# A change to a kernel

A Trainium2 kernel in raw Bass. Each change is traced through the code before it is run; then its result is given, and at the end why.

## The inputs

From the reference program:

~~~python
kernel_name = 'mk_xattn_ffn_d1_seqx_r4_08d96b'
~~~

The reference program's inputs, by name, type and shape:

~~~text
x: float32 [16, 256, 256]
ctx_1024: float32 [16, 256, 256]
L0_xattn_w_q: float32 [256, 256]
L0_xattn_w_k: float32 [256, 256]
L0_xattn_w_v: float32 [256, 256]
L0_xattn_w_o: float32 [256, 256]
L0_ffn_q_node_w: float32 [15, 256]
L0_ffn_q_node_b: float32 [15]
L0_ffn_q_w1: float32 [16, 256, 64]
L0_ffn_q_b1: float32 [16, 64]
L0_ffn_q_w2: float32 [16, 64, 256]
L0_ffn_q_b2: float32 [16, 256]
L0_ffn_k_node_w: float32 [15, 256]
L0_ffn_k_node_b: float32 [15]
L0_ffn_k_w1: float32 [16, 256, 64]
L0_ffn_k_b1: float32 [16, 64]
L0_ffn_k_w2: float32 [16, 64, 256]
L0_ffn_k_b2: float32 [16, 256]
L0_ffn_v_node_w: float32 [15, 256]
L0_ffn_v_node_b: float32 [15]
L0_ffn_v_w1: float32 [16, 256, 64]
L0_ffn_v_b1: float32 [16, 64]
L0_ffn_v_w2: float32 [16, 64, 256]
L0_ffn_v_b2: float32 [16, 256]
~~~

## The kernel

This version passes the check below. Parts that the changes do not touch are left out, as marked.

~~~python
from contextlib import ExitStack
import concourse.bass as bass
import numpy as np
from concourse import mybir
FP, BF, FR, I32 = mybir.dt.float32, mybir.dt.bfloat16, mybir.dt.float32r, mybir.dt.int32
ALU, ACT, AX = mybir.AluOpType, mybir.ActivationFunctionType, mybir.AxisListType
P = 128
NB, S, D = 16, 256, 256
T = S // P
C = D // P
NH = 16
DK = D // NH
HQ = 32 // DK
PARTS = 4
KS = PARTS * DK
KM = KS + 2
TREES, LEAVES, NODES, HID = 3, 16, 15, 64
TL = TREES * LEAVES
RUN = P
NTOK = NB * S
BLOCKS = (NTOK - LEAVES) // RUN + LEAVES
BLOCKS += -BLOCKS % 8
ROWS = BLOCKS * RUN
EPS = 1e-5
NEG = -3.0e38
SC = DK ** -0.5
SC2 = D ** -0.5
PAIRS = NH // 2
STACKS = 4
QP, KP = 3, 2
UNLOADS = 16 * (QP + KP)
LAG = 3
RING = 3
NAL = 25
PIECES = 4
FIRST = 8
U = 4
UP = 4
XB = 8
QB = XB // 2
PAIRB = BLOCKS // 2
QUADB = BLOCKS // 4
W2, B1 = C * HID, C * HID + D
WROW = B1 + 1
def build(nc, x, ctxT, wqT, wkT, wvT, woT, nodeT, nodeb, leafw1, leafw2, out):
    ctx = ExitStack()
    scope = ExitStack()
    with ctx:
        def sb(name, shape, dt=FP, at=ctx):
            return at.enter_context(nc.sbuf_tensor(name, shape, dt))
        def sem(name):
            return ctx.enter_context(nc.semaphore(name))
        def sems(name, n=2):
            return [sem(f"{name}{i}") for i in range(n)]
        xs_dram = [nc.dram_tensor(f"xs_dram{t}", [ROWS, D], FP, kind="Internal").ap() for t in range(TREES)]
        parts_dram = [nc.dram_tensor(f"parts_dram{i}", [2, C, QP, P, S], FP, kind="Internal").ap() for i in range(2)]
        ys_dram = [nc.dram_tensor(f"ys_dram{t}", [ROWS, D], FP, kind="Internal").ap() for t in range(TREES)]
        x1_dram = nc.dram_tensor("x1_dram", [NTOK, D], FP, kind="Internal").ap()
        ident = sb("ident", [P, P])
# ... lines 60 to 63 left out
        onesb = sb("onesb", [P, P], BF)
# ... lines 65 to 84 left out
        pairs = [ctx.enter_context(nc.psum_tensor(f"banks{i}", [P, 2, 512], FP)) for i in range(4)]
        banks = [pairs[i // 2][:, i % 2, :] for i in range(8)]
        def at(name, shape, dt=FP):
            return sb(name, shape, dt, scope)
# ... lines 89 to 105 left out
        mneg = [at(f"mneg{i}", [P, T, NH]) for i in range(2)]
# ... lines 107 to 126 left out
        xb = [sb(f"xb{i}", [P, 4, D]) for i in range(QB)]
# ... lines 128 to 149 left out
        zeroed_first, zeroed = sem("zeroed_first"), sems("zeroed")
# ... lines 151 to 160 left out
        unloaded = sems("unloaded")
# ... lines 162 to 165 left out
        owned_sb, leafcol_sb, leafdiag_sb, leaf_ps, leaves = (
            sem(n) for n in "owned_sb leafcol_sb leafdiag_sb leaf_ps leaves".split())
        scat = [sems(f"scat{t}_", RING) for t in range(TREES)]
        (xbT_ps, xbT_sb, h_ps, h_sb, y_ps, y_sb, w_cp, hT_one, hT_pad) = (
            sem(n) for n in "xbT_ps xbT_sb h_ps h_sb y_ps y_sb w_cp hT_one hT_pad".split())
        xb_in, y_out = sems("xb_in", QB), sems("y_out", QB)
        q_in, k_in = sem("q_in"), sem("k_in")
        v_in = sems("v_in", U)
        (tq_ps, qT_sb, tk_ps, kT_sb, s2_ps, m2_sb, mb2_sb, e2_sb, rs2_sb, pT_ps, pT_sb, o_ps,
         res_sb) = (sem(n) for n in ("tq_ps qT_sb tk_ps kT_sb s2_ps m2_sb mb2_sb e2_sb rs2_sb "
                                     "pT_ps pT_sb o_ps res_sb").split())
        x1r_in, r_out = sems("x1r_in", U), sems("r_out", U)
        def ge(eng, semaphore, value):
            if not isinstance(value, int) or value > 0:
                eng.wait_ge(semaphore, value)
        def apart(eng):
            eng.sem_inc(passed)
        def pipeline(step):
            for b in range(NB + 3):
                step(b, b // 2, b % 2)
        def zero_from(b):
            return 3 * (b + 2) if b <= 4 else 18 + 2 * (b - 4)
        def by_page(ap):
            return ap.rearrange("(s g) d -> s g d", g=BLOCKS)
        def al(m, k):
            return NAL * m + k
        def scattered(eng, tree, m):
            eng.wait_ge(scat[tree][m % RING], 16 * T * (m // RING + 1))
        def st_banks(b, p):
            return S_BANKS if b == NB - 1 and p % 2 == 1 else ST_BANKS
        def has(b, k):
            return 0 <= b + k < NB
        def upto(b, k):
            return min(b + k + 1, NB)
        def ge_edge(eng, semaphore, b, k):
            ge(eng, semaphore, upto(b, k))
        NCONST = 3
        WARM, FILL = 36, 6
        NALC = 11
        S_BANKS, ST_BANKS, W_BANKS, G6, G7 = pairs[0], pairs[1], banks[4:6], banks[6], banks[7]
        block = ctx.enter_context(nc.Block())
        @block.sync
        def _(sp):
            def load_x(b, s):
                ge(sp, xn_done, T * (b - 1))
                sp.dma_start(xt[s][:], x[bass.ds(b * S, S), :].rearrange("(t p) d -> p t d", p=P)).then_inc(x_in[s], 16)
            def load_c(b, s):
                ge(sp, v_ps, b - 1)
                sp.dma_start(ct[s][:], ctxT[bass.ds(b * D, D), :].rearrange("(c p) k -> p c k", p=P)).then_inc(c_in[s], 16)
            def load_xr(b, s):
                ge(sp, x1_sb, b - 1)
                sp.dma_start(xr[s][:], x[bass.ds(b * S, S), :].rearrange("(t p) d -> p t d", p=P)).then_inc(xr_in[s], 16)
            def unload(b, n, s, m):
                hi, lo, hi_sem, lo_sem = ((q_hi, q_lo, qh_sb, ql_sb), (k_hi, k_lo, kh_sb, kl_sb))[m]
                if m == 0:
                    for r in range(4):
                        ge(sp, stacked[r][s], 16 * STACKS * n)
                sp.wait_ge(hi_sem, b + 1)
                sp.wait_ge(lo_sem, b + 1)
                for r, part in enumerate((hi, lo, hi) if m == 0 else (hi, lo)):
                    sp.dma_start(parts_dram[s][m, :, r].rearrange("c p k -> p c k"), part[s][:].bitcast(FP)).then_inc(unloaded[s], 16)
            def stack(b, s, r, ms=(0, 1)):
                ge(sp, st_ps, PAIRS * (b - 2) + 2 * r + 2)
                c, par = r // HQ, r % HQ
                hs = slice(4 * r, 4 * r + 4)
                for m, full in enumerate((q4, k4)):
                    src = parts_dram[s][m, c].rearrange("r (d e n) k -> e (r d) (n k)", e=HQ, n=4)[par]
                    if m in ms:
                        for x in range(2):
                            first = x * DK if m == 0 else 0
                            sp.dma_start(full[s][2 * DK * x:2 * DK * (x + 1), hs, :].bitcast(FP).rearrange("p h k -> p (h k)"),
                                         src[first:first + 2 * DK, :]).then_inc(stacked[r][s], 16)
            def zero_pages(b):
                k = 3 if b <= 3 else 2
                done = zeroed_first if b <= 3 else zeroed[b % 2]
                for tree in range(TREES):
                    sp.dma_start(by_page(xs_dram[tree])[:, zero_from(b):zero_from(b + 1), :],
                                 zero[:, 0:k * D].rearrange("p (r d) -> p r d", d=D)).then_inc(done, 16)
            def load_table(t, k):
                ls = slice(k * LEAVES // PIECES, (k + 1) * LEAVES // PIECES)
                sp.dma_start(wl[t][:, ls, 0:W2], leafw1[t, :, ls, :]).then_inc(wt_late[t], 16)
                sp.dma_start(wl[t][0:HID + 1, ls, W2:WROW], leafw2[t, :, ls, :]).then_inc(wt_late[t], 16)
                sp.dma_start(wl[t][HID + 1:P, ls, W2:WROW],
                             zero[HID + 1:P, 0:WROW - W2].unsqueeze(1).to_broadcast([P - HID - 1, LEAVES // PIECES, WROW - W2])
                             ).then_inc(wt_late[t], 16)
            def first_weights(k):
                ls = slice(k * LEAVES // FIRST, (k + 1) * LEAVES // FIRST)
                sp.dma_start(wl0[:, ls, 0:W2], leafw1[0, :, ls, :]).then_inc(wt_late[0], 16)
                if k == 0:
                    sp.wait_ge(w_pad, 1)
                sp.dma_start(wl0[0:HID + 1, ls, W2:WROW], leafw2[0, :, ls, :]).then_inc(wt_late[0], 16)
            def step(b, n, u):
                if b == NB - 1:
                    sp.wait_ge(xn_done, T * NB)
                    sp.wait_ge(v_ps, NB)
                    for k in range(PIECES):
                        load_table(1, k)
                if b == NB:
                    sp.wait_ge(st_ps, PAIRS * (NB - 1))
                    for k in range(PIECES):
                        load_table(2, k)
                if b == NB - 1:
                    sp.wait_ge(ml_sb, b + 1)
                    sp.wait_ge(st_ps, PAIRS * (b - 1))
                    sp.dma_start(q4[u][KS + 1:KS + 2, :, :].bitcast(FP), m_lo[:].bitcast(FP)).then_inc(m_row, 16)
                if has(b, 3):
                    load_x(b + 3, 1 - u)
                if has(b, 1):
                    stack(b + 1, 1 - u, 2)
                if has(b, 1):
                    stack(b + 1, 1 - u, 3)
                if has(b, 2):
                    unload(b + 2, n + 1, u, 0)
                zero_pages(b)
                if has(b, -1):
                    load_xr(b - 1, 1 - u)
                if has(b, -2):
                    ge(sp, x1_sb, b - 1)
                    sp.dma_start(x1_dram[bass.ds((b - 2) * S, S), :].rearrange("(t p) d -> p t d", p=P),
                                 x1[u][:]).then_inc(x1_out[u], 16)
                if has(b, 2):
                    sp.wait_ge(unloaded[u], UNLOADS * (n + 1) + 16 * QP)
                    unload(b + 2, n + 1, u, 1)
                    stack(b + 2, u, 0, ms=(0,))
                    sp.wait_ge(unloaded[u], UNLOADS * (n + 2))
                    stack(b + 2, u, 0, ms=(1,))
                if has(b, 3):
                    load_c(b + 3, 1 - u)
                if has(b, 2):
                    stack(b + 2, u, 1)
                if 0 <= b - 4 < FIRST:
                    first_weights(b - 4)
            def ramp():
                for b in range(2):
                    load_x(b, b)
                    load_c(b, b)
                unload(0, 0, 0, 1)
                load_x(2, 0)
                sp.wait_ge(unloaded[0], 16 * KP)
                for r in range(2):
                    stack(0, 0, r, ms=(1,))
                unload(0, 0, 0, 0)
                unload(1, 0, 1, 1)
                for r in range(2, 4):
                    stack(0, 0, r, ms=(1,))
                sp.wait_ge(unloaded[0], UNLOADS)
                for r in range(4):
                    stack(0, 0, r, ms=(0,))
                sp.wait_ge(unloaded[1], 16 * KP)
                unload(1, 0, 1, 0)
                for r in range(2):
                    stack(1, 1, r, ms=(1,))
                load_c(2, 0)
                sp.wait_ge(unloaded[1], UNLOADS)
                for r in range(2):
                    stack(1, 1, r, ms=(0,))
                sp.wait_ge(consts, NCONST)
                for b in (-2, -1):
                    zero_pages(b)
            ramp()
            pipeline(step)
            for s in range(2):
                sp.wait_ge(x1_out[s], 16 * (NB // 2))
            def quad_rows(ap, q):
                return by_page(ap)[:, 4 * q:4 * q + 4, :]
            def load_quad(q):
                ge(sp, xbT_ps, 2 * (q - QB + 1))
                sp.dma_start(xb[q % QB][:], quad_rows(xs_dram[q // QUADB], q % QUADB)).then_inc(xb_in[q % QB], 16)
            def store_quad(q):
                sp.wait_ge(y_sb, 2 * (q + 1))
                sp.dma_start(quad_rows(ys_dram[q // QUADB], q % QUADB), yb[q % QB][:]).then_inc(y_out[q % QB], 16)
            sp.wait_ge(zeroed[0], 16 * TREES * 8)
            sp.wait_ge(zeroed[1], 16 * TREES * 7)
            for m in range(NB - RING, NB):
                scattered(sp, 0, m)
# ... lines 341 to 345 left out
            for g in range(TREES * PAIRB):
                if g % 2 == 1:
                    store_quad(g // 2)
                    if g // 2 + QB < TREES * QUADB:
                        load_quad(g // 2 + QB)
            def rows(ap, b):
                return ap[bass.ds(b * S, S), :].rearrange("(t p) d -> p t d", p=P)
            def load_x1r(i, u):
                b = i * U + u
                ge(sp, res_sb, T * (b - U + 1))
                sp.dma_start(x1r[u][:], rows(x1_dram, b)).then_inc(x1r_in[u], 16)
            def store_final(i, u):
                b = i * U + u
                sp.wait_ge(res_sb, T * (b + 1))
                sp.dma_start(rows(out, b), res[u][:]).then_inc(r_out[u], 16)
            sp.wait_ge(y_sb, TREES * PAIRB)
            for u in range(U):
                load_x1r(0, u)
# ... lines 364 to 372 left out
        def _(pe):
            mm = nc.tensor.matmul
            def project(ps, w, actT):
                for o in range(C):
                    for c in range(C):
                        last = mm(ps[:, o * S:o * S + S], w[:, c, o * P:o * P + P], actT(c),
                                  start=(c == 0), stop=(c == C - 1))
                return last
            def scores(b, n, u, j):
                if j % 2 == 0:
                    pe.wait_ge(stacked[j // 2][1 - u], 16 * STACKS * (n + 1 + u))
                ge(pe, max_sb, PAIRS * (b + 1) + j)
                for e in range(2):
                    t, ps, q, k = 2 * j + e, S_BANKS[:, e, :], q4[1 - u], k4[1 - u]
                    mm(ps[:, 0:S], q[0:KS, t, P:S], k[0:KS, t, :], start=True, stop=False)
                    mm(ps[:, S:S + P], q[0:KS, t, 0:P], k[0:KS, t, 0:P], start=False, stop=False)
                for e in range(2):
                    last = mm(S_BANKS[:, e, P:S + P], identb[:], mask2[:], start=False, stop=True)
                last.then_inc(s_ps, 1)
            def scores_T(b, u, p):
                if p == 0:
                    pe.wait_ge(m_row, 32 * (b + 1))
                    if b in (0, 1):
                        pe.wait_ge(k_ones, b + 1)
                if b < NB - 1 or p == 0:
                    ge(pe, exp_sb, PAIRS * b + p)
                elif p >= 2:
                    pe.wait_ge(exp_sb, PAIRS * b + p - 1)
                for e in range(2):
                    t, ps, q, k = 2 * p + e, st_banks(b, p)[:, e, :], q4[u], k4[u]
                    if b < NB - 1:
                        mm(ps[:, 0:S], k[0:KM, t, 0:P], q[0:KM, t, :], start=True, stop=True)
                        last = mm(ps[:, S:S + P], k[0:KM, t, P:S], q[0:KM, t, P:S], start=True, stop=True)
                    else:
                        mm(ps[:, 0:S], k[0:KM, t, 0:P], q[0:KM, t, :], start=True, stop=False)
                        mm(ps[:, S:S + P], k[0:KM, t, P:S], q[0:KM, t, P:S], start=False, stop=False)
                if b == NB - 1:
                    pe.wait_ge(maskT_ok, 2)
                    for e in range(2):
                        ps = st_banks(b, p)[:, e, :]
                        mm(ps[:, 0:P], identb[:], maskT[:], start=False, stop=False)
                        last = mm(ps[:, S:S + P], identb[:], maskT[:], start=False, stop=True)
                last.then_inc(st_ps, 1)
            def weigh(b, u, r):
                c, par = r // HQ, r % HQ
                pe.wait_ge(sel_sb if b < NB - 1 else exp_sb, PAIRS * b + 2 * r + 2)
                if r == 0:
                    pe.wait_ge(v_sb, b + 1)
                if r < HQ:
                    ge(pe, *((a_sb, HQ * (b - 1) + 1) if par == 0 else (aT_sb, b)))
                for kt in range(T):
                    for g in range(4):
                        t = 4 * r + g
                        last = mm(W_BANKS[par][32 * g:32 * g + 32, c * S + kt * P:c * S + S],
                                  vp[u][:, kt, t, :],
                                  pt[:, t, 0:S] if kt == 0 else pt[:, t, S:S + P],
                                  start=(kt == 0), stop=(kt == 1))
                last.then_inc(pv_ps, 1)
            def rows_of(b, par):
                pe.wait_ge(nd_sb, HQ * (b - 1) + par + 1)
                for t in range(T):
                    for c in range(C):
                        last = nc.tensor.transpose(W_BANKS[par][:, (t * C + c) * P:(t * C + c) * P + P],
                                                   nd[par][:, c * S + t * P:c * S + t * P + P], ident[:])
                last.then_inc(ndT_ps, 1)
            def rank(b, u):
                pe.wait_ge(oh_sb, b - 2)
                ge(pe, ml_sb, upto(b, 0))
                o = oh[1 - u]
                mm(G6[:, 128:128 + TL], trib[:], o[:, 0:TL], start=True, stop=True)
                mm(G6[:, 192:192 + TL], trib[:], o[:, TL:2 * TL], start=True, stop=False)
                mm(G6[:, 192:192 + TL], onesb[:], o[:, 0:TL], start=False, stop=True)
                mm(G6[:, 256:256 + TL], onesb[:], o[:, 0:TL], start=True, stop=False)
                mm(G6[:, 256:256 + TL], onesb[:], o[:, TL:2 * TL], start=False, stop=True
                   ).then_inc(rank_ps, 1)
            def step(b, n, u):
                for j in range(PAIRS):
                    if has(b, 1):
                        scores(b, n, u, j)
                    if j >= LAG and has(b, 0):
                        scores_T(b, u, j - LAG)
                    if j < LAG and has(b, -1):
                        scores_T(b - 1, 1 - u, j + PAIRS - LAG)
                    if j == 6 and has(b, 0):
                        weigh(b, u, 0)
                    if j == 0 and b >= NB:
                        rank(b, u)
                    if j in (0, 2, 4) and has(b, -1) and not (j == 0 and b == NB - 1):
                        weigh(b - 1, 1 - u, j // 2 + 1)
                    if j == 0 and has(b, 0):
                        pe.wait_ge(max_sb, PAIRS * (b + 1))
                        ge(pe, xnT_sb, upto(b, 2))
                        ge_edge(pe, sc_sb, b, -3)
                        for t in range(T):
                            last = nc.tensor.transpose(G6[0:NH, t * P:t * P + P], mneg[u][:, t, :], ident[:])
                        last.then_inc(mT_ps, 1)
                    if j == 0 and b == NB - 1:
                        weigh(b - 1, 1 - u, 1)
                    if j == 1 and has(b, 2):
                        pe.wait_ge(xnT_sb, b + 3)
                        ge(pe, x1_sb, upto(b, -2))
                        ge_edge(pe, v_sb, b, 0)
# ... lines 475 to 489 left out
                        ge_edge(pe, ml_sb, b, 0)
                        for t in range(T):
                            for c in range(C):
                                last = nc.tensor.transpose(G6[:, c * S + t * P:c * S + t * P + P],
                                                           xn2s[(b - 2) % RING][:, t, c * P:c * P + P], ident[:])
                        last.then_inc(xn2T_ps, 1)
                    if j == 5 and has(b, 1):
                        pe.wait_ge(c_in[1 - u], 16 * (n + 1 + u))
                        pe.wait_ge(kh_sb, upto(b, 2))
                        pe.wait_ge(kl_sb, upto(b, 2))
                        ge_edge(pe, x1_sb, b, -2)
                        for t in range(T):
                            for c in range(C):
                                last = mm(G7[:, t * D:t * D + D], ct[1 - u][:, c, t * P:t * P + P], wv[:, c, :],
                                          start=(c == 0), stop=(c == C - 1))
                        last.then_inc(v_ps, 1)
                    if j == 5 and has(b, -1):
                        rows_of(b, 1)
                    if j == 6 and has(b, -1):
                        pe.wait_ge(a_sb, HQ * b)
                        for t in range(T):
                            for c in range(C):
                                last = nc.tensor.transpose(W_BANKS[1][:, c * S + t * P:c * S + t * P + P],
                                                           arow[:, t, c * P:c * P + P], ident[:])
                        last.then_inc(aT_ps, 1)
                    if j == 6 and has(b, -2):
                        pe.wait_ge(xn2T_sb, b - 1)
                        for t in range(T):
                            for c in range(C):
                                last = mm(G6[:, t * 64:t * 64 + TREES * NODES], xn2T[:, c * S + t * P:c * S + t * P + P],
                                          ndT[:, c, :], start=(c == 0), stop=(c == C - 1))
                        last.then_inc(node_ps, 1)
                    if j == 7 and has(b, -1):
                        pe.wait_ge(aT_sb, b)
                        pe.wait_ge(v_sb, upto(b, 1))
                        ge_edge(pe, x1_sb, b, -2)
                        for t in range(T):
                            for c in range(C):
                                last = mm(G7[:, t * D:t * D + D], aT[:, c * S + t * P:c * S + t * P + P],
                                          wo[:, c, :], start=(c == 0), stop=(c == C - 1))
                        last.then_inc(wo_ps, 1)
                    if j == 7 and has(b, 3):
                        pe.wait_ge(xn_done, T * (b + 4))
                        ge(pe, sc_sb, upto(b, -2))
                        ge_edge(pe, ml_sb, b, 0)
                        ge_edge(pe, xnT_sb, b, 2)
                        for t in range(T):
                            for c in range(C):
                                last = nc.tensor.transpose(G6[:, c * S + t * P:c * S + t * P + P],
                                                           xn[1 - u][:, t, c * P:c * P + P], ident[:])
                        last.then_inc(xnT_ps, 1)
            def warm(n):
                for _ in range(n):
                    mm(S_BANKS[:, 0, 0:P], onesb[:], onesb[:], start=True, stop=True)
            def first_scores(j):
                if j % 2 == 0:
                    pe.wait_ge(stacked[j // 2][0], 16 * STACKS)
                ge(pe, max_sb, j - 1)
                two = ST_BANKS if j % 2 else S_BANKS
                for e in range(2):
                    t, ps = 2 * j + e, two[:, e, :]
                    mm(ps[:, 0:S], q4[0][0:KS, t, P:S], k4[0][0:KS, t, :], start=True, stop=False)
                    mm(ps[:, S:S + P], q4[0][0:KS, t, 0:P], k4[0][0:KS, t, 0:P], start=False, stop=False)
                for e in range(2):
                    last = mm(two[:, e, P:S + P], identb[:], mask2[:], start=False, stop=True)
                last.then_inc(s_ps, 1)
            def transpose_in(b):
                pe.wait_ge(xn_done, T * (b + 1))
                ge(pe, xnT_sb, b)
                for t in range(T):
                    for c in range(C):
                        last = nc.tensor.transpose(G6[:, c * S + t * P:c * S + t * P + P],
                                                   xn[b % 2][:, t, c * P:c * P + P], ident[:])
                last.then_inc(xnT_ps, 1)
            def ramp():
                pe.wait_ge(ones_ok, 1)
                warm(WARM)
                pe.wait_ge(c_in[0], 16)
                pe.wait_ge(wk_in, 16)
                project(W_BANKS[0], wk, lambda c: ct[0][:, c, :]).then_inc(k_ps, 1)
                warm(FILL)
                pe.wait_ge(ident_ok, 3)
                transpose_in(0)
                warm(FILL)
                pe.wait_ge(xnT_sb, 1)
                pe.wait_ge(wq_in, 16)
                project(G7, wq, lambda c: xnT[:, c * S:c * S + S]).then_inc(q_ps, 1)
                pe.wait_ge(c_in[1], 16)
                project(W_BANKS[1], wk, lambda c: ct[1][:, c, :]).then_inc(k_ps, 1)
                transpose_in(1)
                warm(FILL)
                pe.wait_ge(xnT_sb, 2)
                pe.wait_ge(qh_sb, 1)
                pe.wait_ge(ql_sb, 1)
                project(G7, wq, lambda c: xnT[:, c * S:c * S + S]).then_inc(q_ps, 1)
                warm(FILL)
                pe.wait_ge(weights, 16 * 5)
                pe.wait_ge(qh_sb, 2)
                pe.wait_ge(ql_sb, 2)
                for t in range(T):
                    for c in range(C):
                        last = mm(G7[:, t * D:t * D + D], ct[0][:, c, t * P:t * P + P], wv[:, c, :],
                                  start=(c == 0), stop=(c == C - 1))
                last.then_inc(v_ps, 1)
                pe.wait_ge(mask_ok, 3)
                for j in range(PAIRS):
                    first_scores(j)
                    if j == 5:
                        transpose_in(2)
            ramp()
            pe.wait_ge(consts, NCONST)
            pipeline(step)
            pe.wait_ge(leafdiag_sb, TREES)
            pe.wait_ge(x1_sb, NB)
            mm(G7[:, 0:TREES * BLOCKS], onesb[:], leafdiag[:].rearrange("p r b -> p (r b)"),
               start=True, stop=True).then_inc(leaf_ps, 1)
            G = TREES * PAIRB
            def block_T(i, u):
                g = i * XB + u
                if u % 2 == 0:
                    pe.wait_ge(xb_in[u // 2], 16 * (i + 1))
                ge(pe, xbT_sb, g - 1)
                for c in range(C):
                    for e in range(2):
                        at0 = (c * 2 + e) * P
                        last = nc.tensor.transpose(banks[u % 2][:, at0:at0 + P], xb[u // 2][:, u % 2 * 2 + e, c * P:c * P + P], ident[:])
                last.then_inc(xbT_ps, 1)
# ... lines 617 to 626 left out
            def block_out(i, u):
                g = i * XB + u
                pe.wait_ge(h_sb, 2 * (g + 1))
                ge(pe, y_sb, g - 1)
                for e in range(2):
                    last = mm(banks[4 + u % 2][:, e * D:e * D + D], hT[u % 2][e][:], wb[u % UP][:, e, W2:W2 + D],
                              start=True, stop=True)
                last.then_inc(y_ps, 1)
            def blocks(i, more):
                for u in range(XB):
# ... lines 637 to 662 left out
            def scores(i, u):
                b, w = i * U + u, u % 2
                pe.wait_ge(qT_sb, b + 1)
                pe.wait_ge(kT_sb, b + 1)
                ge(pe, e2_sb, T * (b - 1))
                for t in range(T):
                    for c in range(C):
                        last = mm(banks[2 + w][:, t * S:t * S + S], qT[w][:, c * S + t * P:c * S + t * P + P],
                                  kT[w][:, c * S:c * S + S], start=(c == 0), stop=(c == C - 1))
                last.then_inc(s2_ps, 1)
# ... lines 673 to 714 left out
            def weighed(b, par):
                act.wait_ge(pv_ps, 4 * (b - 1) + 3 + par)
                ge(act, ndT_ps, HQ * (b - 2) + par + 1)
                nc.scalar.copy(nd[par][:], W_BANKS[par][:]).then_inc(nd_sb, 1)
            def step(b, n, u):
                for j in range(PAIRS):
                    if j == 0 and has(b, 2):
                        act.wait_ge(xnT_ps, b + 3)
                        ge(act, q_ps, b + 2)
                        nc.scalar.copy(xnT[:], G6[:]).then_inc(xnT_sb, 1)
                    if j == 2 and has(b, 2):
                        act.wait_ge(q_ps, b + 3)
                        ge(act, unloaded[u], UNLOADS * (n + 1))
                        nc.scalar.copy(q_hi[u][:].rearrange("p c k -> p (c k)"), G7[:]).then_inc(qh_sb, 1)
                    if j == 3 and has(b, -1):
                        weighed(b, 0)
                    if j == 7 and has(b, -1):
                        act.wait_ge(aT_ps, b)
                        ge(act, wo_ps, b - 1)
                        nc.scalar.copy(aT[:], W_BANKS[1][:]).then_inc(aT_sb, 1)
                    if j == 4 and has(b, 2):
                        act.wait_ge(k_ps, b + 3)
                        nc.scalar.copy(k_hi[u][:].rearrange("p c k -> p (c k)"), G7[:]).then_inc(kh_sb, 1)
                    if j == 5 and has(b, -1):
                        weighed(b, 1)
                    if j == 5 and has(b, -2):
                        act.wait_ge(xn2T_ps, b - 1)
                        ge(act, node_ps, b - 2)
                        nc.scalar.copy(xn2T[:], G6[:]).then_inc(xn2T_sb, 1)
                    if j == 6 and has(b, 1):
                        act.wait_ge(v_ps, b + 2)
                        ge(act, pv_ps, 4 * b)
                        nc.scalar.copy(vp[1 - u][:].rearrange("p t h c -> p (t h) c")[:, :, 0:DK],
                                       G7[:].rearrange("p (m c) -> p m c", c=DK)).then_inc(v_sb, 1)
                    if j >= LAG and has(b, 0):
                        exps(b, j - LAG)
                    if j < LAG and has(b, -1) and not (j == 1 and b == NB - 1):
                        exps(b - 1, j + PAIRS - LAG)
                    if j == 1 and has(b, 0):
                        act.wait_ge(mh_sb, b + 1)
                        ge(act, st_ps, PAIRS * (b - 1))
                        if b < NB - 1:
                            act.wait_ge(ml_sb, b + 1)
                        act.dma_start(q4[u][KS:KS + 1, :, :].bitcast(FP), m_hi[:].bitcast(FP)).then_inc(m_row, 16)
                        if b < NB - 1:
                            act.dma_start(q4[u][KS + 1:KS + 2, :, :].bitcast(FP), m_lo[:].bitcast(FP)).then_inc(m_row, 16)
                        else:
                            exps(b - 1, j + PAIRS - LAG)
# ... lines 763 to 767 left out
            def high(part, ps, ready, count, done):
                act.wait_ge(ready, count)
                nc.scalar.copy(part[:].rearrange("p c k -> p (c k)"), ps[:]).then_inc(done, 1)
            def ramp():
                high(k_hi[0], W_BANKS[0], k_ps, 1, kh_sb)
                act.wait_ge(xnT_ps, 1)
                nc.scalar.copy(xnT[:], G6[:]).then_inc(xnT_sb, 1)
                high(q_hi[0], G7, q_ps, 1, qh_sb)
                high(k_hi[1], W_BANKS[1], k_ps, 2, kh_sb)
                act.wait_ge(xnT_ps, 2)
                nc.scalar.copy(xnT[:], G6[:]).then_inc(xnT_sb, 1)
                high(q_hi[1], G7, q_ps, 2, qh_sb)
                act.wait_ge(vp_ones, 2)
                act.wait_ge(v_ps, 1)
                nc.scalar.copy(vp[0][:].rearrange("p t h c -> p (t h) c")[:, :, 0:DK],
                               G7[:].rearrange("p (m c) -> p m c", c=DK)).then_inc(v_sb, 1)
# ... lines 784 to 846 left out
        def _(v):
# ... lines 848 to 900 left out
            def step(b, n, u):
                for j in range(PAIRS):
                    if j == 0 and b == NB - 1:
                        max_rows(b)
                    if j == 0 and has(b, -2):
                        residual(b, n, u)
                    if j == 6 and has(b, -1):
                        divide(b, 1)
                    if j == 7 and has(b, -2):
                        tree(b, n, u)
                    if has(b, 1):
                        v.wait_ge(s_ps, PAIRS * (b + 1) + j + 1)
                        if j == 0:
                            ge(v, mT_ps, b)
                        for t, cols in ((1, slice(0, S)), (0, slice(S, S + P))):
                            last = nc.vector.tensor_reduce(mneg[1 - u][:, t, 2 * j:2 * j + 2], S_BANKS[:, :, cols],
                                                           axis=AX.X, op=ALU.max, negate=True)
                        last.then_inc(max_sb, 1)
                    if j == 0 and has(b, -2):
                        residual_stats(b, u)
                    if j == 0 and has(b, 0) and b < NB - 1:
                        max_rows(b)
                    if j == 0 and b >= NB:
                        for part in (3, 4):
                            allocate(b - 3, part)
                    if j == 2 and has(b, 2):
                        low_part(b, u, q_hi, q_lo, qh_sb, ql_sb)
                    if j == 2 and has(b, -2):
                        v.wait_ge(rstd2, b - 1)
                        ge(v, xn2T_ps, b - 3)
                        if b - 2 >= RING:
                            for r in range(TREES):
                                scattered(v, r, b - 2 - RING)
                        for t in range(T):
                            nc.vector.tensor_scalar(xn2s[(b - 2) % RING][:, t, :], x1[u][:, t, :], mv2[:, t, 0:1],
                                                    rs2[:, t:t + 1], ALU.subtract, ALU.mult).then_inc(xn2_sb, 1)
                    if j >= 3 and has(b, -3) and b < NB:
                        allocate(b - 3, j)
                    if j == 2 and b >= NB:
                        for part in (5, 6):
                            allocate(b - 3, part)
                    if j == 3 and has(b, 3):
                        norm_in(b + 3, n + 1 + u, 1 - u)
                    if j == 4 and has(b, 2):
                        low_part(b, u, k_hi, k_lo, kh_sb, kl_sb)
                    if j == 4 and has(b, -1):
                        divide(b, 0)
                    if j == 5 and has(b, 3):
                        norm_out(b + 3, 1 - u)
            def tree(b, n, u):
# ... lines 951 to 958 left out
                R = T * TREES
# ... lines 960 to 976 left out
                def by_half(tile):
                    return tile[:].unsqueeze(1).to_broadcast([P, T, TL])
# ... lines 979 to 1047 left out
            def ramp():
                norm_in(0, 0, 0)
                low(k_hi[0], k_lo[0], W_BANKS[0], kh_sb, 1, kl_sb)
                norm_out(0, 0)
                norm_in(1, 0, 1)
                norm_out(1, 1)
                low(q_hi[0], q_lo[0], G7, qh_sb, 1, ql_sb)
                low(k_hi[1], k_lo[1], W_BANKS[1], kh_sb, 2, kl_sb)
                norm_in(2, 1, 0)
                low(q_hi[1], q_lo[1], G7, qh_sb, 2, ql_sb)
                for j in range(PAIRS):
                    first_maxima(j)
                    if j == 1:
                        norm_out(2, 0)
# ... lines 1062 to 1091 left out
            K = PAIRB // XB
# ... lines 1093 to 1104 left out
            def maxima(i, u):
                b, w = i * U + u, u % 2
                v.wait_ge(s2_ps, b + 1)
                nc.vector.tensor_reduce(m2[w][:], banks[2 + w][:].rearrange("p (t k) -> p t k", t=T), axis=AX.X,
                                        op=ALU.max, negate=True).then_inc(m2_sb, 1)
                v.wait_ge(m2_sb, b + 1)
                ge(v, e2_sb, T * (b - 1))
# ... lines 1112 to 1144 left out
        def _(gp):
            pool = nc.gpsimd
            pool.memset(ident[:], 0.0).then_inc(ident_ok, 1)
            pool.memset(onesb[:], 1.0).then_inc(ones_ok, 1)
            pool.memset(mhalf[:], -0.5).then_inc(ident_ok, 1)
            pool.memset(mask2[:], 0.0).then_inc(mask_ok, 1)
# ... lines 1151 to 1157 left out
            gp.wait_ge(ident_ok, 3)
            pool.tensor_copy(identb[:], ident[:]).then_inc(mask_ok, 1)
            def late_consts():
                for tile, value in ((cnt[0], 0.0), (pages[0], 0), (ends[0], 0.0), (shift[0], 0.0), (owner, 0.0), (smask, 1.0)):
# ... lines 1162 to 1176 left out
            def rsqrt(b, aggr, mv, ve, var_sem, rs, rstd_sem, prev_read):
                gp.wait_ge(aggr, T * (b + 1))
                ge(gp, *prev_read)
                apart(gp)
                pool.tensor_scalar(ve[:], mv[:, :, 1], EPS, None, ALU.add).then_inc(var_sem, 1)
                gp.wait_ge(var_sem, b + 1)
                pool.tensor_tensor(rs[:], ve[:], mhalf[:], ALU.pow).then_inc(rstd_sem, 1)
            def select(b, p):
                gp.wait_ge(exp_sb, PAIRS * b + p + 1)
                apart(gp)
                for cols in (slice(0, P), slice(S, S + P)):
                    dg = pt[:, 2 * p:2 * p + 2, cols]
                    last = pool.affine_select(out=dg, in_=dg, compare_op=ALU.is_ge, fill=0.0, base=0,
                                              pattern=[[0, 2], [1, P]], channel_multiplier=-1)
                last.then_inc(sel_sb, 1)
            def scatter(m, tree):
                if m == 0:
                    gp.wait_ge(zeroed_first, 16 * TREES * 6)
                else:
                    gp.wait_ge(zeroed[(m + 3) % 2], 16 * TREES * ((m + 1) // 2))
                gp.wait_ge(alloc, al(m, NAL))
                for t in range(T):
                    k = (m * T + t) * TREES + tree
                    gp.indirect_dma_start(xs_dram[tree], bass.IndirectOffsetOnAxis(ap=place[:, k:k + 1], axis=0),
                                          xn2s[m % RING][:, t, :], None).then_inc(scat[tree][m % RING], 16)
            def step(b, n, u):
                for j in range(PAIRS):
                    if j in (0, 2, 4) and has(b, -4) and b < NB - 1:
                        scatter(b - 4, j // 2)
                    if j == 1 and has(b, -2):
                        rsqrt(b - 2, aggr2, mv2, ve2, var2, rs2, rstd2, (xn2_sb, T * (b - 2)))
                    if j == 2 and b >= NB:
                        scatter(b - 4, 2)
                        for tree in range(TREES if b == NB + 2 else TREES - 1):
                            scatter(b - 3, tree)
                    if j == 4 and has(b, 3):
                        rsqrt(b + 3, aggr1, mv1, ve1, var1, rs1, rstd1, (xn_done, T * (b + 3)))
                    if j >= LAG and has(b, 0) and b < NB - 1:
                        select(b, j - LAG)
                    if j < LAG and has(b, -1) and b < NB:
                        select(b - 1, j + PAIRS - LAG)
                    if j == 6 and b == NB - 1:
                        for tree in range(TREES):
                            scatter(b - 4, tree)
                        for tree in range(TREES - 1):
                            scatter(b - 3, tree)
            def ramp():
                rsqrt(0, aggr1, mv1, ve1, var1, rs1, rstd1, (xn_done, 0))
                for s in range(2):
                    pool.memset(vp[s][:], 1.0).then_inc(vp_ones, 1)
                rsqrt(1, aggr1, mv1, ve1, var1, rs1, rstd1, (xn_done, T))
                pool.memset(trib[:], 1.0).then_inc(consts, 1)
                pool.memset(zero[:], 0.0).then_inc(consts, 1)
                gp.wait_ge(consts, 2)
                pool.affine_select(out=trib[:], in_=trib[:], compare_op=ALU.is_gt, fill=0.0, base=0,
                                   pattern=[[1, P]], channel_multiplier=-1).then_inc(consts, 1)
                gp.wait_ge(consts, 3)
                pool.memset(k4[0][KS:KM, :, :].bitcast(FP), 1.0).then_inc(k_ones, 1)
                gp.wait_ge(k_ones, 1)
                rsqrt(2, aggr1, mv1, ve1, var1, rs1, rstd1, (xn_done, 2 * T))
                gp.wait_ge(rstd1, 3)
                pool.memset(k4[1][KS:KM, :, :].bitcast(FP), 1.0).then_inc(k_ones, 1)
                gp.wait_ge(k_ones, 2)
                late_consts()
# ... lines 1241 to 1243 left out
                gp.wait_ge(x1_out[s], 16 * (NB // 2))
            for tree, (rows_all, done) in enumerate(((q_all, q_in), (k_all, k_in))):
                for s in range(QB):
                    gp.wait_ge(y_out[s], 16 * (tree + 1) * QUADB // QB)
                for t in range(NB * T):
                    m = t * TREES + tree
                    gp.wait_ge(y_ps, (tree + 1) * PAIRB + 3 + t * (PAIRB - 3) // (NB * T))
                    gp.indirect_dma_start(rows_all[:, t // T, (t % T) * D:(t % T) * D + D], None, ys_dram[tree],
                                          bass.IndirectOffsetOnAxis(ap=place[:, m:m + 1], axis=0)).then_inc(done, 16)
            for s in range(QB):
                gp.wait_ge(y_out[s], 16 * TREES * QUADB // QB)
            def gather(i, u):
                b = i * U + u
# ... lines 1257 to 1267 left out
def kernel(**a):
# ... lines 1269 to 1278 left out
    def by_dim(w):
        return w.reshape(D, C, NH // C, DK).transpose(0, 1, 3, 2).reshape(D, D)
# ... lines 1281 to 1290 left out
    args = {k: nc.dram_tensor(k, v.shape, mybir.dt.from_np(v.dtype), kind="ExternalInput").ap()
            for k, v in arrays.items()}
    out = nc.dram_tensor("out", (NTOK, D), FP, kind="ExternalOutput").ap()
# ... lines 1294 to 1297 left out
~~~

## The check

Each version is built for the chip and then run in the instruction-level simulator with its race detector on. The run must end, and the outputs must be finite and agree with the reference within bounds. A version can fail by a data race, a semaphore race, a deadlock, NaN or inf, wrong values, a read of memory that it has not written, or a refusal by the build. The simulator fills memory that was never written with NaN and refuses most reads of bytes that still belong to an earlier tile.

## Change 1, to the kernel above

~~~diff
--- before.py
+++ after.py
@@ -169,6 +169,7 @@
         (xbT_ps, xbT_sb, h_ps, h_sb, y_ps, y_sb, w_cp, hT_one, hT_pad) = (
             sem(n) for n in "xbT_ps xbT_sb h_ps h_sb y_ps y_sb w_cp hT_one hT_pad".split())
         xb_in, y_out = sems("xb_in", QB), sems("y_out", QB)
+        xb_first = sem("xb_first")
         q_in, k_in = sem("q_in"), sem("k_in")
         v_in = sems("v_in", U)
         (tq_ps, qT_sb, tk_ps, kT_sb, s2_ps, m2_sb, mb2_sb, e2_sb, rs2_sb, pT_ps, pT_sb, o_ps,
@@ -200,7 +201,8 @@
         def ge_edge(eng, semaphore, b, k):
             ge(eng, semaphore, upto(b, k))
         NCONST = 3
-        WARM, FILL = 36, 6
+        WARM, FILL, FILL_K, FILL_X = 36, 6, 24, 8
+        IDLE = 14, 24, 30, 8, 16, 70, 80
         NALC = 11
         S_BANKS, ST_BANKS, W_BANKS, G6, G7 = pairs[0], pairs[1], banks[4:6], banks[6], banks[7]
         block = ctx.enter_context(nc.Block())
@@ -256,15 +258,6 @@
                 sp.dma_start(wl0[0:HID + 1, ls, W2:WROW], leafw2[0, :, ls, :]).then_inc(wt_late[0], 16)
             def step(b, n, u):
                 if b == NB - 1:
-                    sp.wait_ge(xn_done, T * NB)
-                    sp.wait_ge(v_ps, NB)
-                    for k in range(PIECES):
-                        load_table(1, k)
-                if b == NB:
-                    sp.wait_ge(st_ps, PAIRS * (NB - 1))
-                    for k in range(PIECES):
-                        load_table(2, k)
-                if b == NB - 1:
                     sp.wait_ge(ml_sb, b + 1)
                     sp.wait_ge(st_ps, PAIRS * (b - 1))
                     sp.dma_start(q4[u][KS + 1:KS + 2, :, :].bitcast(FP), m_lo[:].bitcast(FP)).then_inc(m_row, 16)
@@ -276,7 +269,10 @@
                     stack(b + 1, 1 - u, 3)
                 if has(b, 2):
                     unload(b + 2, n + 1, u, 0)
-                zero_pages(b)
+                if b < NB:
+                    zero_pages(b)
+                if b == NB - 1:
+                    zero_pages(b + 1)
                 if has(b, -1):
                     load_xr(b - 1, 1 - u)
                 if has(b, -2):
@@ -295,6 +291,18 @@
                     stack(b + 2, u, 1)
                 if 0 <= b - 4 < FIRST:
                     first_weights(b - 4)
+                if b == NB - 1:
+                    sp.wait_ge(xn_done, T * NB)
+                    sp.wait_ge(v_ps, NB)
+                    for k in range(PIECES):
+                        load_table(1, k)
+                    for later in (b + 2, b + 3):
+                        zero_pages(later)
+                if b in (NB, NB + 1):
+                    sp.wait_ge(st_ps, PAIRS * (NB - 1))
+                    half = PIECES // 2
+                    for k in range((b - NB) * half, (b - NB + 1) * half):
+                        load_table(2, k)
             def ramp():
                 for b in range(2):
                     load_x(b, b)
@@ -302,14 +310,14 @@
                 unload(0, 0, 0, 1)
                 load_x(2, 0)
                 sp.wait_ge(unloaded[0], 16 * KP)
-                for r in range(2):
+                for r in range(4):
                     stack(0, 0, r, ms=(1,))
                 unload(0, 0, 0, 0)
+                sp.wait_ge(unloaded[0], UNLOADS)
+                for r in range(2):
+                    stack(0, 0, r, ms=(0,))
                 unload(1, 0, 1, 1)
                 for r in range(2, 4):
-                    stack(0, 0, r, ms=(1,))
-                sp.wait_ge(unloaded[0], UNLOADS)
-                for r in range(4):
                     stack(0, 0, r, ms=(0,))
                 sp.wait_ge(unloaded[1], 16 * KP)
                 unload(1, 0, 1, 0)
@@ -330,7 +338,12 @@
                 return by_page(ap)[:, 4 * q:4 * q + 4, :]
             def load_quad(q):
                 ge(sp, xbT_ps, 2 * (q - QB + 1))
-                sp.dma_start(xb[q % QB][:], quad_rows(xs_dram[q // QUADB], q % QUADB)).then_inc(xb_in[q % QB], 16)
+                rows = quad_rows(xs_dram[q // QUADB], q % QUADB)
+                if q == 0:
+                    sp.dma_start(xb[0][:, 0:2, :], rows[:, 0:2, :]).then_inc(xb_first, 16)
+                    sp.dma_start(xb[0][:, 2:4, :], rows[:, 2:4, :]).then_inc(xb_in[0], 16)
+                else:
+                    sp.dma_start(xb[q % QB][:], rows).then_inc(xb_in[q % QB], 16)
             def store_quad(q):
                 sp.wait_ge(y_sb, 2 * (q + 1))
                 sp.dma_start(quad_rows(ys_dram[q // QUADB], q % QUADB), yb[q % QB][:]).then_inc(y_out[q % QB], 16)
@@ -445,10 +458,22 @@
                 mm(G6[:, 256:256 + TL], onesb[:], o[:, 0:TL], start=True, stop=False)
                 mm(G6[:, 256:256 + TL], onesb[:], o[:, TL:2 * TL], start=False, stop=True
                    ).then_inc(rank_ps, 1)
+            def maxima_T(b, u):
+                pe.wait_ge(max_sb, PAIRS * (b + 1))
+                ge(pe, xnT_sb, upto(b, 2))
+                ge_edge(pe, sc_sb, b, -3)
+                for t in range(T):
+                    last = nc.tensor.transpose(G6[0:NH, t * P:t * P + P], mneg[u][:, t, :], ident[:])
+                last.then_inc(mT_ps, 1)
+            def warm(n):
+                for _ in range(n):
+                    mm(S_BANKS[:, 0, 0:P], onesb[:], onesb[:], start=True, stop=True)
             def step(b, n, u):
                 for j in range(PAIRS):
                     if has(b, 1):
                         scores(b, n, u, j)
+                    if j == 0 and b == NB - 1:
+                        maxima_T(b, u)
                     if j >= LAG and has(b, 0):
                         scores_T(b, u, j - LAG)
                     if j < LAG and has(b, -1):
@@ -457,15 +482,12 @@
                         weigh(b, u, 0)
                     if j == 0 and b >= NB:
                         rank(b, u)
+                        if b > NB:
+                            warm(IDLE[2 if b == NB + 1 else 5])
                     if j in (0, 2, 4) and has(b, -1) and not (j == 0 and b == NB - 1):
                         weigh(b - 1, 1 - u, j // 2 + 1)
-                    if j == 0 and has(b, 0):
-                        pe.wait_ge(max_sb, PAIRS * (b + 1))
-                        ge(pe, xnT_sb, upto(b, 2))
-                        ge_edge(pe, sc_sb, b, -3)
-                        for t in range(T):
-                            last = nc.tensor.transpose(G6[0:NH, t * P:t * P + P], mneg[u][:, t, :], ident[:])
-                        last.then_inc(mT_ps, 1)
+                    if j == 0 and has(b, 0) and b < NB - 1:
+                        maxima_T(b, u)
                     if j == 0 and b == NB - 1:
                         weigh(b - 1, 1 - u, 1)
                     if j == 1 and has(b, 2):
@@ -493,6 +515,8 @@
                                 last = nc.tensor.transpose(G6[:, c * S + t * P:c * S + t * P + P],
                                                            xn2s[(b - 2) % RING][:, t, c * P:c * P + P], ident[:])
                         last.then_inc(xn2T_ps, 1)
+                        if b == NB + 1:
+                            warm(IDLE[3])
                     if j == 5 and has(b, 1):
                         pe.wait_ge(c_in[1 - u], 16 * (n + 1 + u))
                         pe.wait_ge(kh_sb, upto(b, 2))
@@ -505,6 +529,8 @@
                         last.then_inc(v_ps, 1)
                     if j == 5 and has(b, -1):
                         rows_of(b, 1)
+                        if b == NB:
+                            warm(IDLE[0])
                     if j == 6 and has(b, -1):
                         pe.wait_ge(a_sb, HQ * b)
                         for t in range(T):
@@ -519,6 +545,8 @@
                                 last = mm(G6[:, t * 64:t * 64 + TREES * NODES], xn2T[:, c * S + t * P:c * S + t * P + P],
                                           ndT[:, c, :], start=(c == 0), stop=(c == C - 1))
                         last.then_inc(node_ps, 1)
+                        if b == NB + 1:
+                            warm(IDLE[4])
                     if j == 7 and has(b, -1):
                         pe.wait_ge(aT_sb, b)
                         pe.wait_ge(v_sb, upto(b, 1))
@@ -528,6 +556,8 @@
                                 last = mm(G7[:, t * D:t * D + D], aT[:, c * S + t * P:c * S + t * P + P],
                                           wo[:, c, :], start=(c == 0), stop=(c == C - 1))
                         last.then_inc(wo_ps, 1)
+                        if b == NB:
+                            warm(IDLE[1])
                     if j == 7 and has(b, 3):
                         pe.wait_ge(xn_done, T * (b + 4))
                         ge(pe, sc_sb, upto(b, -2))
@@ -538,9 +568,6 @@
                                 last = nc.tensor.transpose(G6[:, c * S + t * P:c * S + t * P + P],
                                                            xn[1 - u][:, t, c * P:c * P + P], ident[:])
                         last.then_inc(xnT_ps, 1)
-            def warm(n):
-                for _ in range(n):
-                    mm(S_BANKS[:, 0, 0:P], onesb[:], onesb[:], start=True, stop=True)
             def first_scores(j):
                 if j % 2 == 0:
                     pe.wait_ge(stacked[j // 2][0], 16 * STACKS)
@@ -567,10 +594,10 @@
                 pe.wait_ge(c_in[0], 16)
                 pe.wait_ge(wk_in, 16)
                 project(W_BANKS[0], wk, lambda c: ct[0][:, c, :]).then_inc(k_ps, 1)
-                warm(FILL)
+                warm(FILL_K)
                 pe.wait_ge(ident_ok, 3)
                 transpose_in(0)
-                warm(FILL)
+                warm(FILL_X)
                 pe.wait_ge(xnT_sb, 1)
                 pe.wait_ge(wq_in, 16)
                 project(G7, wq, lambda c: xnT[:, c * S:c * S + S]).then_inc(q_ps, 1)
@@ -603,10 +630,15 @@
             pe.wait_ge(x1_sb, NB)
             mm(G7[:, 0:TREES * BLOCKS], onesb[:], leafdiag[:].rearrange("p r b -> p (r b)"),
                start=True, stop=True).then_inc(leaf_ps, 1)
+            warm(IDLE[6])
             G = TREES * PAIRB
             def block_T(i, u):
                 g = i * XB + u
-                if u % 2 == 0:
+                if isinstance(i, int) and g == 0:
+                    pe.wait_ge(xb_first, 16)
+                elif isinstance(i, int) and g == 1:
+                    pe.wait_ge(xb_in[0], 16)
+                elif u % 2 == 0:
                     pe.wait_ge(xb_in[u // 2], 16 * (i + 1))
                 ge(pe, xbT_sb, g - 1)
                 for c in range(C):
@@ -1206,8 +1238,7 @@
                     if j == 1 and has(b, -2):
                         rsqrt(b - 2, aggr2, mv2, ve2, var2, rs2, rstd2, (xn2_sb, T * (b - 2)))
                     if j == 2 and b >= NB:
-                        scatter(b - 4, 2)
-                        for tree in range(TREES if b == NB + 2 else TREES - 1):
+                        for tree in range(TREES):
                             scatter(b - 3, tree)
                     if j == 4 and has(b, 3):
                         rsqrt(b + 3, aggr1, mv1, ve1, var1, rs1, rstd1, (xn_done, T * (b + 3)))
@@ -1216,10 +1247,9 @@
                     if j < LAG and has(b, -1) and b < NB:
                         select(b - 1, j + PAIRS - LAG)
                     if j == 6 and b == NB - 1:
-                        for tree in range(TREES):
-                            scatter(b - 4, tree)
-                        for tree in range(TREES - 1):
-                            scatter(b - 3, tree)
+                        for m in (b - 4, b - 3):
+                            for tree in range(TREES):
+                                scatter(m, tree)
             def ramp():
                 rsqrt(0, aggr1, mv1, ve1, var1, rs1, rstd1, (xn_done, 0))
                 for s in range(2):
@@ -1247,7 +1277,7 @@
                     gp.wait_ge(y_out[s], 16 * (tree + 1) * QUADB // QB)
                 for t in range(NB * T):
                     m = t * TREES + tree
-                    gp.wait_ge(y_ps, (tree + 1) * PAIRB + 3 + t * (PAIRB - 3) // (NB * T))
+                    gp.wait_ge(y_ps, (tree + 1) * PAIRB + t * (PAIRB - 2) // (NB * T))
                     gp.indirect_dma_start(rows_all[:, t // T, (t % T) * D:(t % T) * D + D], None, ys_dram[tree],
                                           bass.IndirectOffsetOnAxis(ap=place[:, m:m + 1], axis=0)).then_inc(done, 16)
             for s in range(QB):
~~~

### Trace

1. Hunks in order.
   - New semaphore `xb_first`; new counts `FILL_K`, `FILL_X` and a seven-entry `IDLE`.
   - sp `step`: both `load_table` groups move to the end of a step. `zero_pages(16)` moves into step 15, and 17 and 18 go after table 1. Table 2 splits over steps 16 and 17.
   - sp `ramp`: the stacks of K for `r` 2 and 3 come earlier; the stacks of Q for 0 and 1 come before `unload(1, 0, 1, 1)`.
   - `load_quad(0)` is split into two DMAs, on `xb_first` and `xb_in[0]`.
   - PE: `maxima_T` becomes a function, placed earlier at b = 15. `warm` moves up and is called at seven tail points, writing `S_BANKS[:, 0, 0:P]` (bank 0).
   - `block_T` waits on `xb_first`, then `xb_in[0]`.
   - gp: tail scatters are regrouped; the gather pacing on `y_ps` is lowered.

2. sp `ramp`. `UNLOADS` = 16*5 = 80. `unload(0,0,0,1)` adds 32 to `unloaded[0]`, and the wait for 16*KP = 32 follows with nothing else in flight on it, so all K parts are in DRAM before the four K stacks. `unload(0,0,0,0)` adds 48 and the wait for 80 is full; then Q stacks. Each `stacked[r][0]` gets two DMAs per `m`, so 64, which equals `16 * STACKS` in `first_scores`. Can the earlier `unload(1,0,1,1)` starve the Q stacks of 2 and 3? It needs `kh_sb` and `kl_sb` at 2. ACT and DVE reach those after q0 and k1, and PE issues that k1 projection with no `stacked` wait in front. No cycle.

3. Warm matmuls in the ramp go from 6 to 24 and 8. They read `onesb` after `ones_ok` and write bank 0 before `first_scores(0)` overwrites it with `start=True`. `transpose_in` uses G6, projections use G7 and banks 4, 5. They stay on PE, and the Trainium skill (TensorE page) states that matmuls start and complete in program order.

4. Tail warms. At b = 15 odd `p` places transposed scores in `S_BANKS`, read by ACT. Could `warm(14)` at b = 16, j = 5 collide with that read? The last such scores, p = 7, are issued at b = 16, j = 2. At j = 4 PE runs `weigh(15, 1, 3)`, whose wait is `exp_sb` >= 120 + 8 = 128, meaning every exp of batch 15 has finished. `warm(IDLE[0])` comes after it. DVE's maxima on that bank ended with `max_sb` 128, waited on by `maxima_T`. Later warms (j = 7 of 16; j = 0, the xn2T and j = 6 spots of 17; j = 0 of 18; after `leaf_ps`) have no foreign reader in printed code. The `tree` and `allocate` bodies are partly left out; their printed PSUM producers are G6 (`rank`, `node_ps`). The first `block_T` then writes bank 0 on the same PE queue, and its reader waits for `xbT_ps`.

5. `maxima_T(15, u)`: only `scores_T(14, 5)` used to stand between the new and the old place. The waits go along: `max_sb` 128, `xnT_sb` 16, `sc_sb` 13. Could `max_sb` 128 need that `scores_T`? DVE gets there at its step 14, j = 7, from `s_ps` 128, which PE produced at step 14; `tree(14)` needs `node_ps` 13, from PE step 14, j = 6. Neither needs step 15. G6's previous use is the node product, read under `sc_sb`. Closed.

6. Table loads. Table 1 keeps `xn_done` 32 and `v_ps` 16; both halves of table 2 keep `st_ps` 120. They are issued later than before, so buffers they overlay are freer. The piece indices are 0, 1 at b = 16 and 2, 3 at b = 17, all four once. `wt_late` totals are unchanged.

7. Zero pages. Calls are 15 and 16, then 17 and 18, each once; `b < NB` stops repeats. Totals: `zeroed[0]` has b = 4, 6, …, 18, 8 calls, 384; `zeroed[1]` has 5, …, 17, 7 calls, 336; sp's final waits match. Scatter 13 waits `zeroed[0]` >= 48*7 = 336, meant for page call 16. May call 18 count toward it? Both are now in step 15, with only issued DMAs and already reached waits between, and the skill's DMA page warns that two DMAs in flight on one semaphore can satisfy an intermediate wait early. Comparable overlap before the change: scatter 11 (gp step 15, j = 6) waits for 288 from call 14, and call 16 at sp step 16 has no printed wait on anything gp does after that scatter. So the order there already rested on the sp queue, and the change widens it. Call 18 now also stands behind the 12 DMAs of table 1. This stays open as a hardware possibility; whether the check's detector counts it is not settled by printed lines.

8. Scatter regrouping. Step 15, j = 6: 11 and 12, three trees each; step 16: 13; step 17: 14; step 18: 15. Tree 2 of 12, 13 and 14 moves earlier, under the same `alloc` wait of 25 per batch that trees 0 and 1 already used. Batch 14 needs allocate parts 3 to 6 of DVE step 17, which need `rank` at PE step 17. gp's `rsqrt(15)` at j = 1 of step 17 precedes its scatter, so DVE is not starved. DVE at step 17 waits for scatters of 12, issued at gp step 15. Each `scat[tree][m % 3]` still gets 32 per batch. No loop.

9. First quad. `xb[0][:, 0:2, :]` signals `xb_first`, the rest `xb_in[0]`. `block_T` u = 0 reads slots 0, 1 and waits `xb_first` 16; u = 1 reads 2, 3 and waits `xb_in[0]` 16. At i = 1, u = 0 the wait is 32, reached by `load_quad(4)`, issued after `xbT_ps` >= 2. This needs i = 0 to be a Python integer; that caller is left out in `blocks`. The `isinstance` test fits a peeled first trip but cannot be confirmed.

10. Gathers. BLOCKS = 48, PAIRB = 24. The new wait runs from 24 to 24 + 31*22//32 = 45 for tree 0 and 48 to 69 for tree 1, all at most 72. Rows are safe because every `y_out` slot reaches 48*(tree+1) first, and `store_quad` waits `y_sb`. The destination's allocation is left out.

11. Weighing. The riskiest printed access is the tail `warm` write to bank 0, closed by `weigh`'s `exp_sb` 128. What remains is the shared `zeroed` count of step 7, already loose before the change, and the unseen caller of step 9. A pass is the likelier forecast, with a semaphore race as the main alternative.

Verdict before the run: it passes the check (chance of passing: 70 in 100).

### Result

The version failed with a semaphore race.

~~~text
SemaphoreRace: SP (I-818) increments semaphore 120:zeroed1 from 288 to 304 and is not ordered after Pool (I-12383)'s wait for it >= 288, which can be met by SP (I-794) (incremented it to 256), SP (I-795) (incremented it to 272), SP (I-796) (incremented it to 288) and also by SP (I-795) (incremented it to 272), SP (I-796) (incremented it to 288) and this update: on hardware the wait may pass after either.
~~~

## Trying a fix

Step 7 saw the shared count but tested other pairs. I-794 to I-796 are call 15 and I-818 opens call 17, moved into step 15; the Pool wait is scatter 12's 288. A separate semaphore for calls 16 to 18, waited in full, then also clears scatters 11 and 13.

~~~diff
--- before.py
+++ after.py
@@ -149,4 +149,5 @@
         x_in, c_in, xr_in = sems("x_in"), sems("c_in"), sems("xr_in")
         zeroed_first, zeroed = sem("zeroed_first"), sems("zeroed")
+        zeroed_last = sem("zeroed_last")
         (stats1, aggr1, var1, rstd1, xn_done, xnT_ps, xnT_sb, q_ps, qh_sb, ql_sb, k_ps, kh_sb, kl_sb,
          v_ps, v_sb, s_ps, max_sb, mT_ps, mh_sb, ml_sb, st_ps, exp_sb, sel_sb, pv_ps, nd_sb, ndT_ps, rden_sb, a_sb, aT_ps, aT_sb,
@@ -240,5 +241,5 @@
             def zero_pages(b):
                 k = 3 if b <= 3 else 2
-                done = zeroed_first if b <= 3 else zeroed[b % 2]
+                done = zeroed_first if b <= 3 else zeroed[b % 2] if b < NB else zeroed_last
                 for tree in range(TREES):
                     sp.dma_start(by_page(xs_dram[tree])[:, zero_from(b):zero_from(b + 1), :],
@@ -348,6 +349,7 @@
                 sp.wait_ge(y_sb, 2 * (q + 1))
                 sp.dma_start(quad_rows(ys_dram[q // QUADB], q % QUADB), yb[q % QB][:]).then_inc(y_out[q % QB], 16)
-            sp.wait_ge(zeroed[0], 16 * TREES * 8)
-            sp.wait_ge(zeroed[1], 16 * TREES * 7)
+            sp.wait_ge(zeroed[0], 16 * TREES * 6)
+            sp.wait_ge(zeroed[1], 16 * TREES * 6)
+            sp.wait_ge(zeroed_last, 16 * TREES * 3)
             for m in range(NB - RING, NB):
                 scattered(sp, 0, m)
@@ -1225,4 +1227,6 @@
                 if m == 0:
                     gp.wait_ge(zeroed_first, 16 * TREES * 6)
+                elif m + 3 >= NB:
+                    gp.wait_ge(zeroed_last, 16 * TREES * 3)
                 else:
                     gp.wait_ge(zeroed[(m + 3) % 2], 16 * TREES * ((m + 1) // 2))
~~~

Both `zeroed` counts now end at 288, which scatters 11 and 12 await in full, so no later call can stand in for an earlier one. Scatters 13 to 15 and sp wait for all 144 of `zeroed_last`. Scatter 13 also waits for calls 17 and 18, whose issue needs nothing from it. One more semaphore and races hidden elsewhere, likely in the tail or at left-out lines, are the remaining risks. Chance of passing: 77 in 100.

The patched version passed the check.

The run confirms that giving calls 16 to 18 their own count removes the reported race, and it showed no second fault; the patched version was not run on a chip. This is a cure: each wait for 288 on `zeroed` or for 144 on `zeroed_last` is for the full total of its semaphore. It gives up an overlap, since scatter 13 now also waits for calls 17 and 18. The message names only the wait of scatter 12, so this run does not prove that scatters 11 and 13 needed the change.

## Why change 1 failed

The deciding rule is from the Trainium skill's DMA page: two DMAs in flight on one semaphore can satisfy a wait before the first has landed. An increment that a wait did not count is safe when it is ordered after that wait, or after the increments that the wait counted. For scatter 12's wait, the increments of call 17 were ordered after neither. Before the change, the `x1_sb` wait of the step after a zero call likely covered it, through the later `load_xr` on the same queue. By that page a chip could be harmed: a late zero write could erase scattered rows.

The trace in hindsight. Step 7 reached the right mechanism, then excused it as "already rested on the sp queue" and left it open as a hardware possibility. Its "already reached waits" between calls 16 and 18 was not shown either: `ge(sp, x1_sb, b - 1)` there asks for 14, which no earlier SP wait asks for. It never computed the wait of scatter 12.

Its claim of comparable earlier looseness was unsound: it looked only for an order after what gp does, while an order after the counted increments is enough. In the old kernel `load_xr(b - 1, 1 - u)` followed `zero_pages(b)` on the same queue, and the next step's `ge(sp, x1_sb, b - 1)` came before the next call of that parity. Both transfers span 128 partitions, hence 16 engines. By the DMA page an engine's semaphore write lands after all its earlier writes, so the full count of the `load_xr` DMA implies that the zero call landed. That `residual` waits for `xr_in` is not printed, so this protection is likely rather than shown. Moving calls 16, 17 and 18 into step 15 put each ahead of the wait that had likely protected it.

Step 11 repeated the unsound claim as "already loose before the change" and ranked this below a pass.

To carry over. When a change pulls a DMA forward that shares a counting semaphore with an earlier one, compute every wait on that semaphore below the final total. Check that each moved increment which a wait does not count is still ordered after that wait, or after the increments that the wait counts. If it is ordered after neither, the count can be ambiguous.
